# A change to a kernel

A Trainium2 kernel in Tile. Each change is traced through the code before it is run; then its result is given, and at the end why.

## The inputs

The reference program's inputs, by name, type and shape:

~~~text
x: float32 [1, 64, 64, 96]
L0_conv_in_proj_w: float32 [96, 384]
L0_conv_conv_w: float32 [192, 1, 3, 3]
L0_conv_conv_b: float32 [192]
L0_conv_x_proj_w: float32 [192, 38]
L0_conv_dt_proj_w: float32 [6, 192]
L0_conv_dt_proj_b: float32 [192]
L0_conv_A_log: float32 [192, 16]
L0_conv_D_skip: float32 [192]
L0_conv_out_proj_w: float32 [192, 96]
L0_conv_ln_g: float32 [192]
L0_conv_ln_b: float32 [192]
L1_conv_in_proj_w: float32 [384, 96]
L1_conv_conv_w: float32 [192, 1, 3, 3]
L1_conv_conv_b: float32 [192]
L1_conv_x_proj_weight: float32 [4, 38, 192]
L1_conv_dt_projs_weight: float32 [4, 192, 6]
L1_conv_dt_projs_bias: float32 [4, 192]
L1_conv_A_logs: float32 [4, 192, 16]
L1_conv_Ds: float32 [4, 192]
L1_conv_ln_gamma: float32 [192]
L1_conv_ln_beta: float32 [192]
L1_conv_out_proj_w: float32 [96, 192]
~~~

## The kernel

This version passes the check below. Parts that the changes do not touch are left out, as marked.

~~~python
from contextlib import ExitStack
from functools import partial
import concourse.bass as bass
import concourse.tile as tile
from concourse import mybir
from concourse._compat import with_exitstack
from concourse.masks import make_identity
F32 = mybir.dt.float32
BF16 = mybir.dt.bfloat16
AF = mybir.ActivationFunctionType
ALU = mybir.AluOpType
AX = mybir.AxisListType
PSUM = bass.MemoryType.PSUM
DRAM = bass.MemoryType.DRAM
HW = 64
L = HW * HW
DM = 96
DI = 192
NS = 16
NP = NS // 2
RK = 6
TC = 1024
HT = TC // 2
NCH = L // TC
SR = HT // HW
NEAR = 3 * HW
FEWER = ((64, 1, 2), (32, 2, NP))
GONE = -106.0
NB = 96
NX = 2 * NB + 2 * RK
NC = NB + 2 * RK + NS
V_CW, V_CB, V_G, V_B, V_D = 0, 9, 10, 11, 12
NV = 16
HALF = (slice(0, 64), slice(64, 128))
# ... lines 35 to 47 left out
):
    nc = tc.nc
    const = ctx.enter_context(tc.tile_pool(name="const", bufs=1))
    pers = ctx.enter_context(tc.tile_pool(name="pers", bufs=1))
    wts = ctx.enter_context(tc.tile_pool(name="wts", bufs=1))
# ... lines 53 to 56 left out
    def load_exp_ln():
        table("natural_log_exp_and_others")
    load_exp_ln()
    ident = const.tile([128, 128], F32, name="ident")
    make_identity(nc, ident)
    pos = const.tile([128, 128], F32, name="pos")
    nc.vector.memset(pos, 0.0)
    for half in HALF:
        nc.vector.memset(pos[half, half], 1.0 / DI)
    fold = const.tile([128, 128], F32, name="fold")
    for half in HALF:
        nc.vector.tensor_add(fold[:, half], ident[:, HALF[0]], ident[:, HALF[1]])
    fold2 = const.tile([128, 128], F32, name="fold2")
    nc.vector.tensor_scalar_mul(fold2, fold, 0.5)
    wide = []
    for h in range(2):
        t = const.tile([128, 128], F32, name=f"wide{h}")
        nc.vector.memset(t, 0.0)
        for half in HALF:
            nc.vector.tensor_copy(t[HALF[h], half], ident[HALF[h], HALF[h]])
        wide.append(t)
    one = const.tile([128, 1], F32, name="one")
# ... lines 79 to 101 left out
    u = [pers.tile([128, L // 2], F32, name=f"u{T}") for T in range(3)]
    y = [pers.tile([128, L // 2], F32, name=f"y{T}") for T in range(3)]
    carry = pers.tile([128, 3, NP], F32, name="carry")
    xs = dpool.tile([DM, L], F32, name="xs")
    szd = [dpool.tile([3, 128, L // 2], F32, name=f"szd{l}") for l in range(2)]
    xp = ExitStack()
    xT = xp.enter_context(tc.tile_pool(name="xT0", bufs=1)).tile([DM + 1, L], F32, name="xT0")
# ... lines 109 to 111 left out
    with tc.tile_pool(name="ld", bufs=8) as ld, tc.tile_pool(
        name="ldp", bufs=4, space=PSUM
    ) as ldp:
# ... lines 115 to 118 left out
        for g in range(8):
# ... lines 120 to 122 left out
            nc.scalar.copy(
# ... lines 124 to 128 left out
    def columns(t, h, cols):
        return t.rearrange("p (c r w) -> p w c r", c=NCH, w=HW)[:, cols]
    def of_columns(t, h):
        return t.rearrange("p (w c h r) -> p w c h r", c=NCH, h=2, r=SR)[:, :, :, h, :]
    def along(d, t):
        return t[:, ::-1] if d else t
    def scan_weights(l, p, queue):
        D = 1 + l
        lp = 2 * l + p
        w = swp.tile([128, 2, 3, NC], F32, tag=f"xw{p}", name=f"xw{lp}")
# ... lines 139 to 142 left out
        for d in range(D):
            r = slice(NB + RK * d, NB + RK * d + RK)
            rr = slice(RK * d, RK * d + RK)
            hi = slice(64 * d, 64 * d + 64)
            c0 = NB + 2 * RK + NS * d
            for half in HALF:
                for to, of in ((slice(0, NC - NS), slice(0, NC - NS)), (slice(NC - NS, NC), slice(c0, c0 + NS))):
                    queue.dma_start(
                        out=w[half, d, 0:2, to],
                        in_=xpw[lp, :, d, of].rearrange("(b p) c -> p b c", b=2),
                    )
                    queue.dma_start(out=w[half, d, 2, to], in_=xpw[lp, hi, 2, of])
                queue.dma_start(
                    out=v[r, d, 0:2, half], in_=dtw[lp, rr, d, :].rearrange("r (b p) -> r b p", b=2)
                )
                queue.dma_start(out=v[r, d, 2, half], in_=dtw[lp, rr, 2, hi])
                for b, (of, q) in enumerate(((HALF[0], d), (HALF[1], d), (hi, 2))):
                    queue.dma_start(
                        out=v[NC : NC + 1, d, b, half],
                        in_=alb[lp, of, q, NS : NS + 1].rearrange("p o -> o p"),
                    )
                queue.dma_start(
                    out=e[half, d, 0:2, :],
                    in_=alb[lp, :, d, :].rearrange("(b p) n -> p b n", b=2),
                )
                queue.dma_start(out=e[half, d, 2, :], in_=alb[lp, hi, 2, :])
        return w, v, (a, e, D)
    def layer_weights(l, queue):
        w = {"st": st[l], "next": st[1]}
        w["ipw"] = wts.tile([DM, 2 * DI], F32, name=f"ipw{l}")
        queue.dma_start(out=w["ipw"], in_=ipw[l])
        v = w["v"] = wts.tile([128, 3, NV], F32, name=f"v{l}")
        op = w["op"] = wts.tile([128, 3, DM], F32, name=f"op{l}")
        for half in HALF:
            queue.dma_start(out=v[half], in_=vec[l].rearrange("(b p) n -> p b n", b=3))
        for half in HALF:
            queue.dma_start(out=op[half], in_=opw[l].rearrange("(b p) n -> p b n", b=3))
        w["ds"] = wts.tile([128, 3], F32, name=f"ds{l}")
        nc.vector.reduce_sum(w["ds"], v[:, :, V_D : V_D + 4], axis=AX.X)
        return w
    def decays(am):
        for a, e, D in am:
            for h, half in enumerate(HALF):
                tc.keep_in_program_order(
                    nc.scalar.activation(a[half, 0, 0:D], e[half, 0:D, :, h:NS:2], AF.Exp)
                )
            nc.vector.tensor_scalar_mul(a[:, 1, 0:D], a[:, 0, 0:D], -0.5)
            nc.vector.tensor_scalar_mul(a[:, 0, 0:D], a[:, 0, 0:D], -1.0)
        return [a for a, e, D in am]
    def row_of(rows, m, dst):
        for h, half in enumerate(HALF):
            q = 2 * m + h
            nc.sync.dma_start(
                out=dst[half], in_=rows[q : q + 1, :].to_broadcast(dst[half].shape)
            )
    def both(dst, src, queue=nc.sync):
        for half in HALF:
            for h in range(2):
                queue.dma_start(out=dst[half, ..., h, :], in_=src[HALF[h]])
    class Ordered:
        def __init__(self, engine):
            self.engine = engine
        def __getattr__(self, name):
            op = getattr(self.engine, name)
            return lambda *args, **more: tc.keep_in_program_order(op(*args, **more))
    pe, act, dve, pool, sp = (
        Ordered(e) for e in (nc.tensor, nc.scalar, nc.vector, nc.gpsimd, nc.sync)
    )
    def near_scans(weights, ds):
        xw, dwb = (v[0] for v in weights[:2])
        WN = 4 * NEAR
        with ExitStack() as sc:
            once = sc.enter_context(tc.tile_pool(name="near", bufs=1, reuse_waits="tile"))
            nb = sc.enter_context(tc.tile_pool(name="nearb", bufs=2, reuse_waits="tile"))
            pps = sc.enter_context(tc.tile_pool(name="nearp", bufs=1, space=PSUM, reuse_waits="tile"))
            dram = sc.enter_context(tc.tile_pool(name="neard", bufs=1, space=DRAM))
            def parts(t):
                return t.rearrange("p (d w) -> p d w", w=NEAR)
            xd = once.tile([128, WN], F32, name="nxd")
            nc.gpsimd.memset(xd[96:128], 1.0)
            steady = once.tile([128, 2, NEAR], F32, name="steady")
            nc.gpsimd.memset(steady, 1.0)
            nc.gpsimd.memset(steady[:, :, 0:1], 0.0)
            kinds = ((NEAR, 0, 1),) + FEWER
            live = {}
            top = once.tile([128, len(kinds), 3, 4], F32, name="top")
            most = once.tile([128, len(kinds) + 1, 3], F32, name="most")
            flag = once.tile([1, 1], mybir.dt.int32, name="flag")
# ... lines 231 to 238 stand in the diff
                ps = live["mean", c] = live["mean"][:, c % 2]
                for T in range(3):
                    pe.matmul(
                        ps, average[:, T], u[T][:, HT * c : HT * (c + 1)],
                        start=(T == 0), stop=(T == 2),
                    )
            def centre(c):
                s, ps = slice(HT * c, HT * (c + 1)), live.pop(("mean", c))
                for T in range(3):
                    dve.scalar_tensor_tensor(
                        y[T][:, s], u[T][:, s], ds[:, T : T + 1], ps, ALU.mult, ALU.subtract
# ... lines 250 to 284 stand in the diff
            def stored(what, first):
                kept = {}
                for w in (NEAR, kinds[-1][0]):
                    rows = dram.tile([NS, 4 * w], F32, name=f"n{what}{w}")
                    rows = kept[w] = rows.rearrange("n (d w) -> n d w", w=w)
                    sp.dma_start(out=rows, in_=parts(xd[first : first + NS])[:, :, 0:w])
                return kept
            def fetched(what, kept, i):
                n, m0, m1 = kinds[i]
                t = once.tile([128, m1 - m0, 4, n], F32, name=f"n{what}b{n}")
                for h, half in enumerate(HALF):
                    if n in kept:
                        to, of = t[half], kept[n][2 * m0 + h : 2 * m1 : 2]
                    else:
                        to, of = t[half, 0], kept[NEAR][2 * m0 + h, :, 0:n]
                    (sp if what == "B" else pool).dma_start(
                        out=to, in_=of.unsqueeze(0).to_broadcast(to.shape)
                    )
                return t.rearrange("p n d w -> p (n d w)")
            rows = stored("B", 0)
            more = stored("C", NC - NS)
            B = [fetched("B", rows, i) for i in range(len(kinds))]
            cb = [fetched("C", more, i) for i in range(len(kinds))]
            pd = []
            for T in range(3):
                if T == 0:
                    yb = pps.tile([128, 2, 512], F32, tag="y", name="npd0")
                if T == 2:
                    yb = pps.tile([128, 2, 512], F32, tag="m", name="npd2")
                ps = yb[:, T % 2, 0 : 2 * NEAR]
                pd.append(ps)
                for h, half in enumerate(HALF):
                    pe.matmul(
# ... lines 318 to 323 stand in the diff
            w, ln, t, v, sums = (
                once.tile([128, 3, 2 * NEAR], F32, name=f"n{nm}")
                for nm in ("w", "ln", "t", "v", "sums")
            )
            dt, du = (
                once.tile([128, 3, 2, 2 * NEAR], F32, name=f"n{nm}") for nm in ("dt", "du")
            )
            for T in range(3):
                act.activation(w[:, T], pd[T], AF.Abs)
                act.activation(w[:, T], w[:, T], AF.Exp, scale=-1.0)
                act.activation(ln[:, T], w[:, T], AF.Ln, bias=one)
                act.activation(t[:, T], w[:, T], AF.Identity, bias=one)
                dve.scalar_tensor_tensor(v[:, T], pd[T], 0.0, ln[:, T], ALU.max, ALU.add)
                dve.scalar_tensor_tensor(
                    w[:, T], t[:, T], -1.0, w[:, T], ALU.add, ALU.subtract
                )
                dve.tensor_sub(v[:, T], v[:, T], w[:, T])
            tc.keep_in_program_order(nc.scalar.preload_act_table_set("exp_and_others"))
            def across(t, T):
                for h in range(2):
                    sp.dma_start(out=t[HALF[1 - h], T, h, :], in_=t[HALF[h], T, h, :])
            def steps_of(T):
                for h, half in enumerate(HALF):
                    act.copy(dt[half, T, h], v[half, T])
                    dve.tensor_mul(du[half, T, h], v[half, T], us[half, T, h])
                across(dt, T)
                across(du, T)
                dve.tensor_tensor_scan(
                    sums[:, T], steady.rearrange("p d w -> p (d w)"), v[:, T], 0.0,
                    ALU.mult, ALU.add,
                )
            def sums_of(T):
                for h, half in enumerate(HALF):
                    act.copy(S[half, T, h], sums[half, T])
                across(S, T)
            def four(t, T):
                return t[:, T].rearrange("p q (d w) -> p (q d) w", w=NEAR)
            def reach():
                for i, (n, m0, m1) in enumerate(kinds):
                    dve.tensor_mul(
                        top[:, i],
                        S.rearrange("p t q (d w) -> p t (q d) w", w=NEAR)[:, :, :, n - 1],
                        most[:, i, :].unsqueeze(2).to_broadcast([128, 3, 4]),
                    )
                dve.reduce_max(
                    most[:, len(kinds), 0:1], top.rearrange("p i a b -> p (i a b)"), axis=AX.X
                )
                live["most"] = pps.tile([128, 2, 512], F32, tag="j", name="nmost")[0:1, 0, 0:128]
                pe.transpose(live["most"], most[:, len(kinds), 0:1], ident)
            def reached():
                dve.reduce_max(most[0:1, len(kinds), 1:2], live.pop("most"), axis=AX.X)
                dve.tensor_scalar(flag, most[0:1, len(kinds), 1:2], GONE, None, ALU.is_le)
            units = [(T, ks) for T in range(3) for ks in ((0,), (1, 2))]
            units[4:] = units[:3:-1]
            def states(j):
                T, ks = units[j]
                o = 0
                for i in ks:
                    n, m0, m1 = kinds[i]
                    for m in range(m0, m1):
                        yield n, m, slice(o, o + 4 * n)
# ... lines 385 to 425 left out
            def scan(j):
# ... lines 427 to 429 left out
                b = pps.tile([128, 2, 512], F32, tag="m", name=f"nbw{j}")
# ... lines 431 to 434 left out
                for i in ks:
                    n, m0, m1 = kinds[i]
                    s = slice(o, o + 4 * n * (m1 - m0))
                    (dve if j == len(units) - 1 else pool).tensor_mul(hc[:, s], h[:, s], cb[i])
                    o = s.stop
            def add(j):
# ... lines 441 to 443 left out
                if first:
                    live["y"] = pps.tile([128, 2, 512], F32, tag="y", name=f"ny{T}")
                    live["done"] = 0
                blocks = live["y"].rearrange("p a b -> p (a b)")[:, 0 : 4 * NEAR].rearrange(
                    "p (k s w) -> p k s w", k=k, w=HW
                )
                for n, m, s in states(j):
                    w = min(n, HW)
# ... lines 452 to 454 left out
                    cuts = [0] + [c for c in (done // HW, 2) if 0 < c < n // w] + [n // w]
                    for r0, r1 in zip(cuts, cuts[1:]):
                        pe.matmul(
                            blocks[:, r0:r1, :, 0:w], fold2, of[:, r0:r1],
                            start=(r0 * HW >= done), stop=not first and (m in (0, NP - 1)),
# ... lines 460 to 463 left out
            def sum_up(T):
                ps = live.pop(("ps", T)).rearrange("p k s w -> p s k w")
                yT = y[T]
                nears = [
                    (yT[HALF[0], 0:NEAR], ps[HALF[0], 0]),
                    (yT[HALF[1], L // 2 - NEAR :][:, ::-1], ps[HALF[1], 1]),
                ]
                nears = [(to.rearrange("p (k w) -> p k w", w=HW), of) for to, of in nears]
                for h, half in enumerate(HALF):
                    for d, cols in enumerate((slice(0, k), slice(HW - k, HW))):
# ... lines 474 to 477 left out
                        nears.append((columns(yT[half], h, cols), of[:, :, :, h, :]))
                for to, of in nears:
                    dve.tensor_add(to, of, to)
            def near_views(T):
                half0, half1 = HALF
                w = y[T].rearrange("p (q w) -> p q w", w=HW)
                return [
                    (half0, slice(0, NEAR), w[:, 0:k]),
                    (half1, slice(0, NEAR), w[:, L // 2 // HW - k :]),
                    (slice(0, 128), slice(NEAR, NEAR + 32 * k), w[:, :, 0:k]),
                    (slice(0, 128), slice(NEAR + 32 * k, NEAR + 64 * k), w[:, :, HW - k :]),
                ]
            def near_mean(T):
                if T == 0:
                    live["mean"] = pps.tile([128, 2, 512], F32, tag="B", name="nmn")[:, 0]
                    pe.matmul(
                        live["mean"][:, 0 : 2 * NEAR], zeros, steady[0:1].rearrange("p d w -> p (d w)"),
                        start=True, stop=False, skip_group_check=True,
                    )
                for n, (rows, cols, of) in enumerate(near_views(T)):
                    pe.matmul(
                        live["mean"][rows, cols], pos[:, rows], of,
                        start=False, stop=(T == 2), skip_group_check=True,
                    )
            def near_centre(T):
                for n, (rows, cols, to) in enumerate(near_views(T)):
                    of = live["mean"][rows, cols].rearrange("p (q w) -> p q w", w=HW if n < 2 else k)
                    to = to[rows]
                    if n < 2:
                        to, of = to[:, :, k : HW - k], of[:, :, k : HW - k]
                    dve.tensor_sub(to, to, of)
# ... lines 509 to 560 left out
    def far_scans(weights):
        xw, dwb, (am, *_) = (v[0] for v in weights)
        with ExitStack() as sc:
            pre = sc.enter_context(tc.tile_pool(name="fpre", bufs=1))
            mn = sc.enter_context(tc.tile_pool(name="fmn", bufs=2))
            pps = sc.enter_context(tc.tile_pool(name="fps", bufs=1, space=PSUM))
# ... lines 567 to 571 left out
            halves = [slice(0, HT), slice(HT, TC)]
            load_exp_ln()
            def chunk(k, p, d, c):
                first = c == (NCH - 1 if d else 0)
                cols = TC // HW
                us = []
                for T in range(3):
                    ps = pps.tile([128, TC], F32, tag="m", name=f"fu{k}_{T}")
                    for h in range(2):
                        if p == 0:
                            nc.tensor.matmul(
                                ps[:, halves[h]], wide[h], u[T][:, HT * c : HT * (c + 1)],
# ... lines 584 to 586 left out
                        for q, s in enumerate(halves):
                            w0 = cols * c + cols // 2 * q
                            nc.tensor.matmul(
                                of_columns(ps[:, s], h), wide[h],
                                columns(u[T], h, slice(w0, w0 + cols // 2)), start=True, stop=True,
                            )
                    t = pre.tile([128, TC], F32, tag=f"us{T}", name=f"fus{k}_{T}")
                    nc.scalar.copy(t, ps)
                    us.append(t)
                ps = pps.tile([128, TC], F32, tag="m", name=f"fpj{k}")[0:NC]
                for s in halves:
                    for T in range(3):
                        nc.tensor.matmul(
                            ps[:, s], xw[0:64, 0, T, :], us[T][0:64, s],
                            start=(T == 0), stop=(T == 2),
                        )
                nc.scalar.copy(xd[0:NC], ps)
                C = dram.tile([NS, TC], F32, tag="C", name=f"fC{k}")
                nc.sync.dma_start(out=C, in_=xd[NC - NS : NC])
                B3 = pre.tile([NB, TC], BF16, tag="B3", name=f"fB3{k}")
                left = pre.tile([NB, TC], F32, tag="left", name=f"fleft{k}")
                nc.scalar.copy(B3, xd[0:NB])
                for r, of in ((32, xd), (64, xd), (64, left)):
                    q = slice(r, r + 32)
                    nc.gpsimd.tensor_sub(left[q], of[q], B3[q])
                    nc.gpsimd.tensor_copy(B3[q], left[q])
                for T in range(3):
                    ps = pps.tile([128, TC], F32, tag="m", name=f"fpd{k}_{T}")
                    for s in halves:
                        nc.tensor.matmul(
                            ps[:, s], dwb[96 : NC + 1, 0, T, :], xd[96 : NC + 1, s],
# ... lines 618 to 632 left out
                    nc.vector.tensor_mul(du, dt, us[T])
# ... lines 634 to 637 left out
                    nc.scalar.copy(sums[:, T : T + 1], along(d, S)[:, TC - 1 : TC])
                    yp = pps.tile([128, TC], F32, tag="y", name=f"fy{k}_{T}")
                    for m in range(NP):
# ... lines 641 to 645 left out
                        B = pps.tile([128, TC], F32, tag="B", name=f"fB{k}_{T}_{m}")
# ... lines 647 to 658 left out
                        nc.scalar.copy(carry[:, T, m : m + 1], along(d, h)[:, TC - 1 : TC])
# ... lines 660 to 664 left out
                    for h, half in enumerate(HALF):
                        if p == 0:
                            to, of = y[T][half, HT * c : HT * (c + 1)], yp[half, halves[h]]
                        else:
                            to = columns(y[T][half], h, slice(cols * c, cols * (c + 1)))
                            of = of_columns(yp[half], h)
                        nc.vector.tensor_add(to, of, to)
            for k, (p, d, c) in enumerate(GROUPS):
                chunk(k, p, d, c)
    def scans(weights, pps, ready, later):
        xw, dwb, _ = weights
# ... lines 676 to 684 left out
        with ExitStack() as sc:
# ... lines 686 to 691 left out
            halves = [slice(0, HT), slice(HT, TC)]
# ... lines 693 to 704 left out
            def spare(name, tag="v"):
                if tag[0] == "b":
                    return pps.tile([128, TC], F32, tag=tag, name=name)[:, 0:HT]
                return pps.tile([128, HT], F32, tag=tag, name=name)
            def views(t, c):
                k = SR // 2
                v = t.rearrange("p (r two w) -> p r two w", two=2, w=HW)[:, k * c : k * (c + 1)]
                def part(o):
                    return lambda s: s.rearrange("p (r two w) -> p r two w", two=2, w=HW)[:, :, o, :]
# ... lines 714 to 716 left out
            def prelude(k):
# ... lines 718 to 720 left out
                def turn(T):
                    t = pre.tile([128, HT // 2], F32, tag="turn", name=f"turn{k}_{T}")
                    v = views(u[T], c)[1][0]
                    t3 = t.rearrange("p (r w) -> p r w", w=HW)
                    act.copy(t3, v)
                    act.copy(v[:, :, ::-1], t3)
                def project(h):
                    ps = me["pj", h] = spare(f"pj{k}_{h}", tags[h])
                    for T in range(3):
                        pe.matmul(
                            ps[0:NC], xw[p][HALF[h], d, T, :], chunk(u[T], c)[HALF[h]],
                            start=(T == 0), stop=(T == 2),
                        )
                def projected(h):
                    act.copy(xd[0:NC, halves[h]], me["pj", h][0:NC])
                def first_part(h):
                    if h == 0:
                        me["B3"] = pre.tile([NB, TC], BF16, tag="B3", name=f"B3{k}", bufs=3)
                    act.copy(me["B3"][:, halves[h]], me["pj", h][0:NB])
                def less_part(h):
                    pe.matmul(
                        me["pj", h][0:NB], less, me["B3"][:, halves[h]],
                        start=False, stop=True, skip_group_check=True,
                    )
                def next_part(part, h):
                    q = slice(0, 64 - 32 * part)
                    act.copy(me["B3"][q, halves[h]], me["pj", h][q])
                def rows():
                    me["C"] = dram.tile([NS, TC], F32, tag="C", name=f"C{k}")
                    sp.dma_start(out=me["C"], in_=xd[NC - NS : NC])
# ... lines 751 to 757 left out
                def tokens_B_out():
                    t = me["BT"] = pre.tile([128, 8, NS], F32, tag="BT", name=f"BT{k}", bufs=2)
                    act.copy(
# ... lines 761 to 773 left out
                def tokens_du_out(e):
# ... lines 775 to 777 left out
                    act.copy(t, me["tu", e][:, 0:384].rearrange("p (b h c) -> p h b c", h=2, c=64))
                def delta(T):
                    def begin():
                        ps = me["pd", T] = spare(f"pd{k}_{T}", tags[2 + T])
                        for h, half in enumerate(HALF):
                            pe.matmul(
                                ps[half], dwb[p][96 : NC + 1, d, T, half],
                                xd[96 : NC + 1, halves[h]], start=True, stop=True,
# ... lines 786 to 884 left out
            ):
# ... lines 886 to 894 left out
                load_exp_ln()
                am.extend(decays(weights[2]))
# ... lines 897 to 934 left out
            def products(k):
# ... lines 936 to 940 left out
                for i, (slot, counts) in enumerate(turns):
# ... lines 942 to 946 left out
                    for s, count in enumerate(counts):
# ... lines 948 to 953 left out
            def product(k, i, e, h, n):
# ... lines 955 to 960 left out
                act.mul(
# ... lines 962 to 964 left out
            def in_psum(c, ready):
                r = ready["r", c] = pps.tile([128, HT], F32, tag="y0", name=f"r{c}")
                act.copy(r, chunk(u[0], c))
            def early_norms():
                steps = []
                squares = [chunk(u[T], 0) for T in range(3)]
                for c, lead, at, end in ((3, 0, 3, 9), (2, 4, 9, 15), (1, 12, 15, 21)):
                    me, mean = {}, chunk(u[1], c)
                    def average(me, c, of, T, what):
                        if T == 0:
                            me[what] = spare(f"{what}{c}")
                        pe.matmul(me[what], pos, of[T], start=(T == 0), stop=(T == 2))
                    def keep(me, mean):
                        act.copy(mean, me["em"])
# ... lines 979 to 986 left out
                    for T in range(3):
                        steps += [
                            (lead + T, partial(average, me, c, of, T, "em")),
                            (at + 2 * T, partial(centre, T, c, mean)),
                            (at + 2 * T + 1, partial(square, T, c)),
                            (end + T, partial(average, me, c, squares, T, "ev")),
                        ]
                    steps += [(lead + 2.5, partial(keep, me, mean)), (end + 2.5, partial(root, me, c))]
                me, of = {}, [chunk(y[T], 0) for T in range(3)]
                for T, at in enumerate((24, 26, 28)):
                    steps += [(at, partial(average, me, 0, of, T, "em"))]
                steps += [(28, lambda: ready.update(mean=me["em"]))]
                steps += [(23.2, partial(in_psum, 3, ready))]
# ... lines 1000 to 1007 left out
            def fetch_c(k, m):
                cb = state[k]["C", m] = mn.tile([128, TC], F32, tag="cb", name=f"cb{k}_{m}")
                for h, half in enumerate(HALF):
# ... lines 1011 to 1016 left out
            def stage_B(j):
                k, T, m = units[j]
                ps = live["b", j] = pps.tile([128, TC], F32, tag=f"b{j % 2}", name=f"b{j}")
# ... lines 1020 to 1023 left out
            def stage_t(j):
                k, T, m = units[j]
                ps = live["b", j] = pps.tile([128, TC], F32, tag="b1", name=f"b{j}")
# ... lines 1027 to 1053 left out
            def stage_k(j):
                k, T, m = units[j]
                p, d, c = GROUPS[k]
                if c != (NCH - 1 if d == 0 else 0):
                    act.copy(carry[:, T, m : m + 1], along(d, live["h", j])[:, TC - 1 : TC])
# ... lines 1059 to 1062 left out
            def stage_r(j):
# ... lines 1064 to 1066 left out
                if m == 0:
                    ps = live["y", T] = pps.tile([128, HT], F32, tag=f"y{T}", name=f"ys{j}")
                    parts = [(chunk(y[T], c), lambda s: s)] if (p, d) != (1, 0) else views(y[T], c)
                    for q, (view, f) in enumerate(parts):
                        pe.matmul(f(ps), ident, view, start=(q == 0), stop=False)
                ps = live["y", T]
                for h, half in enumerate(HALF):
# ... lines 1074 to 1076 left out
            def stage_y(j):
                k, T, m = units[j]
                p, d, c = GROUPS[k]
                if m == NP - 1:
                    ps = live.pop(("y", T))
                    parts = [(chunk(y[T], c), lambda s: s)] if (p, d) != (1, 1) else views(y[T], c)
                    for view, f in parts:
                        act.copy(view, f(ps))
            steps = [
                (PER * (k - 1) + slot, n, step)
                for k in range(len(GROUPS)) for n, (slot, step) in enumerate(prelude(k))
            ]
            steps += [(at, len(steps) + n, step) for n, (at, step) in enumerate(early_norms())]
# ... lines 1090 to 1112 left out
    def start_y(mul, ds, T, s=slice(0, L // 2)):
        mul(y[T][:, s], u[T][:, s], ds[:, T : T + 1])
    def head(l, xT, w):
        ipw_s, v, ds = w["ipw"], w["v"], w["ds"]
        with ExitStack() as sc:
# ... lines 1118 to 1120 left out
            pad = [cv.tile([128, NCH, SR + 2, HW + 2], F32, name=f"pad{l}_{b}") for b in range(3)]
            for t in pad:
                pool.memset(t[:, :, :, 0:1], 0.0)
                pool.memset(t[:, :, :, HW + 1 : HW + 2], 0.0)
                pool.memset(t[HALF[0], 0, 0, 1 : HW + 1], 0.0)
                pool.memset(t[HALF[1], NCH - 1, SR + 1, 1 : HW + 1], 0.0)
            diag = cv.tile([128, 9, 128], F32, name=f"diag{l}")
            for k in range(9):
                act.mul(diag[:, k, :], ident, v[:, 2, V_CW + k : V_CW + k + 1])
# ... lines 1130 to 1132 left out
            W2 = HW + 2
# ... lines 1134 to 1153 left out
            def project(b, c):
                ps = live["in", b, c] = room(f"in{l}_{b}_{c}", (c + c // 2) % 2)
                for h, half in enumerate(HALF):
# ... lines 1157 to 1161 left out
            def padded(b, c):
                copy = dve.tensor_copy if (b, c) == (1, 2) else act.copy
                copy(
                    pad[b][:, c, 1 : SR + 1, 1 : HW + 1],
                    live.pop(("in", b, c)).rearrange("p (r w) -> p r w", w=HW),
                )
            def borders(b):
                t, n = pad[b], NCH - 1
                row = slice(1, HW + 1)
                h0, h1 = HALF
# ... lines 1172 to 1175 left out
            def gate(b, c):
                ps = live["z", b, c] = room(f"z{l}_{b}_{c}", c % 2)
                for h, half in enumerate(HALF):
# ... lines 1179 to 1191 left out
            def source(b, s, i, j):
                return pad[b][:, s, i : i + SR, j : j + HW]
            def silu(b, cut, of):
                act.activation(
                    u[b][:, cut].rearrange("p (c r w) -> p c r w", r=SR, w=HW), of(), AF.Silu,
                    bias=v[:, b, V_CB : V_CB + 1],
                )
            def whole(of):
                return live.pop(of).rearrange("p (c r w) -> p c r w", c=1, w=HW)
            def tap_pe(b, c, k):
                if k == 0:
                    live["cp", c] = room(f"cp{l}_{b}_{c}", c % 2)
                i, j = taps[k]
                pe.matmul(
                    live["cp", c].rearrange("p (r w) -> p r w", w=HW), diag[:, 3 * i + j, :],
                    source(b, c, i, j), start=(k == 0), stop=(k == 8),
                )
            def tap_dve(b, c, k):
                i, j = taps[k]
                o, n = i * W2 + j, 1 if b == 2 else 2
                if k == 0:
                    live["acc", b, c] = cvp.tile(
                        [128, 3 * HT], F32, tag="acc", name=f"acc{l}_{b}_{c}", bufs=2
                    )[:, 0 : n * SR * W2]
                acc = live["acc", b, c]
                acc = acc.rearrange("p (c t) -> p c t", c=n)[:, :, 0 : SR * W2 - 2]
                of = pad[b].rearrange("p c r w -> p c (r w)")[:, c : c + n, o : o + SR * W2 - 2]
                wk = weight(b, i, j)
                if k == 0:
                    dve.tensor_scalar_mul(acc, of, wk)
                else:
                    dve.scalar_tensor_tensor(acc, of, wk, acc, ALU.mult, ALU.add)
            def tap_act(b, c, k):
                t = cw.tile(
                    [128, HT], F32, tag="tap" if k else "sum", name=f"tap{l}_{b}_{c}_{k}",
                    bufs=3 if k else 2,
                )
                live["tap" if k else "sum", b, c, k] = t
                act.mul(t.rearrange("p (r w) -> p r w", w=HW), source(b, c, *taps[k]), weight(b, *taps[k]))
            def tap_pool(b, c, k):
                acc = live["sum", b, c, 0]
                pool.tensor_add(acc, acc, live.pop(("tap", b, c, k)))
            steps = []
            def at(t, step, *args):
                steps.append((t, len(steps), partial(step, *args)))
            t = 2.5
            for b in (1, 0, 2):
                for c in (2, 3, 1, 0) if b == 1 else (3, 2, 0, 1):
                    at(t, project, b, c)
                    at(t + 1.6, padded, b, c)
                    t += 1.15
                at(t + 0.5, borders, b)
            for c, k0, k1 in ((3, 0, 3), (2, 0, 3), (3, 3, 9), (2, 3, 9)):
                for k in range(k0, k1):
                    at(t, tap_pe, 2, c, k)
# ... lines 1247 to 1252 stand in the diff
                    at(t + 1.3, gated, b, c)
                    t += 1.06
            t = 6.3
            for b, c, k0, k1 in (
                (1, 2, 0, 3), (1, 0, 0, 3), (1, 2, 3, 9), (1, 0, 3, 9), (0, 0, 0, 9), (2, 0, 0, 9)
            ):
                n = 1 if b == 2 else 2
                for k in range(k0, k1):
                    at(t, tap_dve, b, c, k)
                    t += 0.77 if b == 2 else 1.33
                if k1 == 9:
                    at(
                        t + 0.1, silu, b, slice(HT * c, HT * (c + n)),
                        lambda b=b, c=c: live.pop(("acc", b, c)).rearrange(
                            "p (c r w) -> p c r w", r=SR, w=W2
                        )[:, :, :, 0:HW],
                    )
            t = 10.6
            for b, c, k0, k1 in (
                (0, 3, 0, 3), (0, 2, 0, 3), (0, 3, 3, 9), (0, 2, 3, 9), (2, 1, 0, 9)
            ):
                for k in range(k0, k1):
                    at(t - 1.5, tap_act, b, c, k)
                    if k:
                        at(t + 0.01, tap_pool, b, c, k)
                        t += 1.29
                if k1 == 9:
                    at(t + 0.1, silu, b, slice(HT * c, HT * (c + 1)), partial(whole, ("sum", b, c, 0)))
            for _, _, step in sorted(steps, key=lambda at: at[:2]):
                step()
            return [
                partial(start_y, pool.tensor_scalar_mul, ds, b, slice(HT * c, HT * (c + 2)))
                for b, c in ((1, 2), (1, 0), (2, 2), (0, 2), (0, 0), (2, 0))
            ]
    def centre_all():
        with tc.tile_pool(name="fmean", bufs=2, space=PSUM) as ps:
            for c in range(NCH):
                cut = slice(HT * c, HT * (c + 1))
                pm = ps.tile([128, HT], F32, tag="m", name=f"fm{c}")
                for T in range(3):
                    nc.tensor.matmul(pm, pos, y[T][:, cut], start=(T == 0), stop=(T == 2))
                for T in range(3):
                    nc.vector.tensor_sub(y[T][:, cut], y[T][:, cut], pm)
    def tail(l, w, xT):
        op, v = w["op"], w["v"]
        with ExitStack() as sc:
            fin = sc.enter_context(tc.tile_pool(name=f"fin{l}", bufs=3, reuse_waits="tile"))
            fps = sc.enter_context(tc.tile_pool(name=f"fps{l}", bufs=2, space=PSUM, reuse_waits="tile"))
            order = range(NCH - 1, -1, -1)
            sz, live = {}, {}
            for c in order:
# ... lines 1304 to 1308 left out
                cut = slice(TC * c, TC * (c + 1))
                sp.dma_start(out=xT[:, cut], in_=xs[:, cut])
            def at(c):
                return slice(HT * c, HT * (c + 1))
# ... lines 1313 to 1316 left out
            def variance(c):
                pv = live["v", c] = fps.tile([128, HT], F32, tag="v", name=f"v_{l}_{c}")
                for T in range(3):
                    pe.matmul(pv, pos, live.pop(("sq", c, T)), start=(T == 0), stop=(T == 2))
# ... lines 1321 to 1341 left out
            def project(c):
                po = live["o", c] = fps.tile([DM, 2, HT], F32, tag="o", name=f"o{l}_{c}")
                for T in range(3):
                    for h, half in enumerate(HALF):
# ... lines 1346 to 1358 left out
            load_exp_ln()
# ... lines 1360 to 1376 left out
    def last_tail(w, xT, pps, ready):
        op, v = w["op"], w["v"]
        with ExitStack() as sc:
# ... lines 1380 to 1383 left out
            def cut(c):
                return slice(HT * c, HT * (c + 1))
# ... lines 1386 to 1388 left out
            for c in order:
                for T in blocks:
                    sp.dma_start(out=sz[c, T], in_=szd[1][T, :, cut(c)])
                xc = slice(TC * c, TC * (c + 1))
# ... lines 1393 to 1402 left out
            def variance():
                ps = live["var"] = pps.tile([128, HT], F32, tag="v", name="var0")
                for T in blocks:
                    pe.matmul(ps, pos, live["sq", T], start=(T == 0), stop=(T == 2))
            def root(c):
                r = live["r", c] = pps.tile([128, HT], F32, tag="y0", name=f"r{c}")
                if c:
                    act.copy(r, u[0][:, cut(c)])
# ... lines 1411 to 1420 left out
            def scaled(c, T):
                if c == 3:
                    if T != 1:
                        live["q3"] = pps.tile([128, TC], F32, tag="b1", name=f"q{c}{T}")
                    q = live["q3"][:, cut(T % 2)]
                else:
                    q = pps.tile([128, HT], F32, tag=f"y{1 + T % 2}", name=f"q{c}{T}")
# ... lines 1428 to 1445 left out
            def project(c):
                po = pps.tile([128, TC], F32, tag=f"b{1 - c % 2}", name=f"o{c}")[0:DM]
                po = live["o", c] = po.rearrange("p (h t) -> p h t", h=2)
                for T in blocks:
                    for h, half in enumerate(HALF):
# ... lines 1451 to 1458 left out
            def tokens(c):
                for h in range(2):
                    g = 2 * c + h
                    pt = pps.tile([128, HT], F32, tag="y0" if g == 1 else "v", name=f"t{g}")
                    pt = pt[:, 0 : 4 * DM].rearrange("p (j c) -> p j c", j=4)
                    for j in range(4):
                        t = slice(g * HT + 128 * j, g * HT + 128 * (j + 1))
                        pe.transpose(pt[:, j], xT[:, t], ident[0:DM, 0:DM])
                    ob = fin.tile([128, 4, DM], F32, tag="ob", name=f"ob{g}", bufs=4)
                    (dve.tensor_copy if g == 1 else act.copy)(ob, pt)
# ... lines 1469 to 1474 left out
            for T in (0, 1):
                gated(3, T)
            scaled(3, 2)
            root(2)
            gated(3, 2)
            scaled(2, 0)
            gated(2, 0)
            pool_scaled(2, 2)
            affine(2, 2)
            pool_scaled(1, 2)
            pool_gated(2, 2)
            project(3)
            for T in blocks:
                centre(T)
                square(T)
            affine(1, 2)
            scaled(2, 1)
            root(1)
            gated(2, 1)
            pool_scaled(1, 1)
            pool_gated(1, 2)
            variance()
            add(3)
            affine(1, 1)
            pool_gated(1, 1)
            scaled(1, 0)
            root(0)
            gated(1, 0)
            project(2)
            tokens(3)
            pool_scaled(0, 2)
            affine(0, 2)
            pool_gated(0, 2)
            for T in (0, 1):
                scaled(0, T)
            for T in (0, 1):
                gated(0, T)
            project(1)
            add(2)
            tokens(2)
            project(0)
            add(1)
            tokens(1)
            add(0)
            tokens(0)
    ahead = {}
    def look_ahead():
        ahead["w"] = layer_weights(1, sp)
        ahead["sw"] = [scan_weights(1, 1, sp)]
    def look_further():
        ahead["sw"] = [scan_weights(1, 0, sp)] + ahead["sw"]
    for l in range(2):
        w = ahead.pop("w") if l else layer_weights(0, nc.sync)
        sw = list(zip(*(ahead.pop("sw") if l else [scan_weights(0, 0, nc.sync)])))
        later = head(l, ones, w)
        xp.close()
        if l:
            sums = ctx.enter_context(
                tc.tile_pool(name="pps", bufs=1, space=PSUM, reuse_waits="tile")
            )
            ready = {}
            scans(sw, sums, ready, later)
        else:
            covered = near_scans(sw, w["ds"])
            with tc.If(covered < 1):
                for T in range(3):
                    start_y(nc.scalar.mul, w["ds"], T)
                far_scans(sw)
                centre_all()
        xp = ExitStack()
        xT = xp.enter_context(tc.tile_pool(name=f"xT{l + 1}", bufs=1, reuse_waits="tile")).tile(
            [DM + 1, L], F32, name=f"xT{l + 1}"
        )
        if not l:
            nc.gpsimd.memset(xT[DM : DM + 1], 1.0)
        ones, xT = xT, xT[0:DM]
        last_tail(w, xT, sums, ready) if l else tail(l, w, xT)
    xp.close()
def _packed(inputs):
    import numpy as np
    a = {k: np.asarray(v) for k, v in inputs.items()}
    f = np.float32
    c0, c1 = (lambda n: a["L0_conv_" + n]), (lambda n: a["L1_conv_" + n])
    ipw = np.stack([c0("in_proj_w"), c1("in_proj_w").T])
    opw = np.stack([c0("out_proj_w"), c1("out_proj_w").T])
    vec = np.zeros((2, DI, NV), f)
    for l, (c, g, b) in enumerate(((c0, "ln_g", "ln_b"), (c1, "ln_gamma", "ln_beta"))):
        vec[l, :, V_CW : V_CW + 9] = c("conv_w").reshape(DI, 9)
        vec[l, :, V_CB] = c("conv_b")
        vec[l, :, V_G] = c(g)
        vec[l, :, V_B] = c(b)
    vec[0, :, V_D : V_D + 4] = c0("D_skip")[:, None]
    vec[1, :, V_D : V_D + 4] = c1("Ds").T
    def direction(l, k):
        if l == 0:
            return c0("x_proj_w"), c0("dt_proj_w"), c0("A_log"), c0("dt_proj_b")
        return (
            c1("x_proj_weight")[k].T,
            c1("dt_projs_weight")[k].T,
            c1("A_logs").reshape(4, DI, NS)[k],
            c1("dt_projs_bias")[k],
        )
    xpw = np.zeros((4, 128, 3, NX), f)
    dtw = np.zeros((4, 2 * RK, 3, 128), f)
    alb = np.zeros((4, 128, 3, NS + 1), f)
    lo, hi = slice(0, 128), slice(128, DI)
    for l in range(2):
        for p in range(2):
            for d in range(2):
                xw, dw, al, bi = direction(l, 2 * p + d)
                for T, rows, ch in ((d, lo, lo), (2, slice(64 * d, 64 * d + 64), hi)):
                    o = xpw[2 * l + p, rows, T]
                    for r in range(3):
                        o[:, 32 * r + NS * d : 32 * r + NS * d + NS] = xw[ch, RK : RK + NS]
                        k = NB + 2 * RK + 32 * r + NS * d
                        o[:, k : k + NS] = xw[ch, RK + NS :]
                    o[:, NB + RK * d : NB + RK * d + RK] = xw[ch, :RK]
                    dtw[2 * l + p, RK * d : RK * d + RK, T, rows] = dw[:, ch]
                    alb[2 * l + p, rows, T, :NS] = al[ch]
                    alb[2 * l + p, rows, T, NS] = bi[ch]
    gavg = np.kron(np.eye(32), np.full((3, 3), 1.0 / 3.0)).astype(f)
    return {
        "x": a["x"].reshape(L, DM), "ipw": ipw, "opw": opw, "vec": vec, "xpw": xpw,
        "dtw": dtw, "alb": alb, "gavg": gavg,
    }
def kernel(**inputs):
# ... lines 1601 to 1613 left out
    args.append(nc.dram_tensor("out_0_dram", (L, DM), F32, kind="ExternalOutput").ap())
# ... lines 1615 to 1617 left out
    return r.results[0]["out_0_dram"].reshape(1, HW, HW, DM)
~~~

## The check

Each version is built for the chip and then run in the instruction-level simulator with its race detector on. The run must end, and the outputs must be finite and agree with the reference within bounds. A version can fail by a data race, a semaphore race, a deadlock, NaN or inf, wrong values, a read of memory that it has not written, or a refusal by the build. The simulator fills memory that was never written with NaN and refuses most reads of bytes that still belong to an earlier tile. Tile gives a tile its slot at its first write; tiles of one tag take their slots in the order in which the code first writes them, while other ready work may be reordered; a deadlock over slots is found when the kernel is built.

## Change 1, to the kernel above

~~~diff
--- before.py
+++ after.py
@@ -231,8 +231,6 @@
             zeros = once.tile([1, 128], F32, name="zeros")
             nc.gpsimd.memset(zeros, 0.0)
             average = once.tile([128, 3, 128], F32, name="average")
-            for T in range(3):
-                act.mul(average[:, T], pos, ds[:, T : T + 1])
             def mean(c):
                 if c % 2:
                     live["mean"] = pps.tile([128, 2, 512], F32, tag="B", name=f"nm{c}")
@@ -250,35 +248,33 @@
                     )
             us = S = once.tile([128, 3, 2, 2 * NEAR], F32, name="nus")
             k = NEAR // HW
+            pj = pps.tile([128, 2, 512], F32, tag="j", name="npj")[0:NC, :, 0 : 2 * NEAR]
+            def outer(h, t):
+                if h:
+                    return t[:, L // 2 - NEAR :][:, ::-1]
+                return t[:, 0:NEAR]
+            def side(t, h, o):
+                if o:
+                    return columns(t, h, slice(HW - k, HW))[:, ::-1, ::-1, ::-1]
+                return columns(t, h, slice(0, k))
+            where = [
+                (pj[:, 0, NEAR * h : NEAR * (h + 1)], h, partial(outer, h)) for h in range(2)
+            ] + [
+                (
+                    of_columns(pj[:, 1, NEAR * o : NEAR * (o + 1)], 1 - h if o else h), h,
+                    partial(lambda t, h, o: side(t, h, o), h=h, o=o),
+                )
+                for o in range(2) for h in range(2)
+            ]
+            for to, h, of in where:
+                for T in (1, 0, 2):
+                    pe.matmul(
+                        to, xw[HALF[h], 0, T, :], of(u[T])[HALF[h]],
+                        start=(T == 1), stop=(T == 2),
+                    )
+            load_exp_ln()
             for T in range(3):
-                ps = pps.tile([128, 2, 512], F32, tag="ymB"[T], name=f"nu{T}")
-                pe.matmul(
-                    ps[:, 0, 0:NEAR], wide[0], u[T][:, 0:NEAR], start=True, stop=True
-                )
-                pe.matmul(
-                    ps[:, 0, NEAR : 2 * NEAR], wide[1], u[T][:, L // 2 - NEAR :][:, ::-1],
-                    start=True, stop=True,
-                )
-                for h in range(2):
-                    pe.matmul(
-                        of_columns(ps[:, 1, 0:NEAR], h), wide[h],
-                        columns(u[T], h, slice(0, k)), start=True, stop=True,
-                    )
-                    pe.matmul(
-                        of_columns(ps[:, 1, NEAR : 2 * NEAR], 1 - h), wide[h],
-                        columns(u[T], h, slice(HW - k, HW))[:, ::-1, ::-1, ::-1],
-                        start=True, stop=True,
-                    )
-                for q, copy in enumerate((act.copy, dve.tensor_copy)):
-                    copy(us[:, T, q], ps[:, q, 0 : 2 * NEAR])
-            pj = pps.tile([128, 2, 512], F32, tag="j", name="npj")[0:NC, :, 0 : 2 * NEAR]
-            for T in range(3):
-                for q in range(2):
-                    pe.matmul(
-                        pj[:, q], xw[HALF[q], 0, T, :], us[HALF[q], T, q],
-                        start=(T == 0), stop=(T == 2),
-                    )
-            load_exp_ln()
+                act.mul(average[:, T], pos, ds[:, T : T + 1])
             xq = xd[0:NC].rearrange("p (q w) -> p q w", q=2)
             act.copy(xq[:, 0], pj[:, 0])
             dve.tensor_copy(xq[:, 1], pj[:, 1])
@@ -318,6 +314,27 @@
                         ps[half], dwb[96 : NC + 1, 0, T, half],
                         xd[96 : NC + 1, 2 * NEAR * h : 2 * NEAR * (h + 1)], start=True, stop=True,
                     )
+            for T in range(3):
+                ps = pps.tile([128, 2, 512], F32, tag="BjB"[T], name=f"nu{T}")
+                pe.matmul(
+                    ps[:, 0, 0:NEAR], wide[0], u[T][:, 0:NEAR], start=True, stop=True
+                )
+                pe.matmul(
+                    ps[:, 0, NEAR : 2 * NEAR], wide[1], u[T][:, L // 2 - NEAR :][:, ::-1],
+                    start=True, stop=True,
+                )
+                for h in range(2):
+                    pe.matmul(
+                        of_columns(ps[:, 1, 0:NEAR], h), wide[h],
+                        columns(u[T], h, slice(0, k)), start=True, stop=True,
+                    )
+                    pe.matmul(
+                        of_columns(ps[:, 1, NEAR : 2 * NEAR], 1 - h), wide[h],
+                        columns(u[T], h, slice(HW - k, HW))[:, ::-1, ::-1, ::-1],
+                        start=True, stop=True,
+                    )
+                for q, copy in enumerate((dve.tensor_copy, dve.tensor_copy)):
+                    copy(us[:, T, q], ps[:, q, 0 : 2 * NEAR])
             am = decays(weights[2])[0]
             for i, (n, m0, m1) in enumerate(kinds):
                 dve.reduce_max(most[:, i, :], am[:, 0, 0, :, m0:m1], axis=AX.X)
@@ -1247,6 +1264,7 @@
                     t += 0.95
                 if k1 == 9:
                     at(t + 0.3, silu, 2, slice(HT * c, HT * (c + 1)), partial(whole, ("cp", c)))
+            t += 0 if l else 5.5
             for b in range(3):
                 for c in range(NCH):
                     at(t, gate, b, c)
~~~

### Trace

1. Hunks in diff order.
 - 231: the three `act.mul(average...)` writes leave their place after `average` is made.
 - 250, removed part: the `nu{T}` spreads (tags y, m, B) and the projection from `us`.
 - 250, added part: `outer`, `side`, `where`, a projection into `pj` (tag j, two banks) straight from `u`. `load_exp_ln()` follows it, then `average`.
 - 318: the `nu{T}` spreads return after the `npd` matmuls with tags B, j, B. Both copies into `us` are on `dve`.
 - 1247: gate steps of layer 0 start 5.5 later in the sort key.

2. `average`: who writes it before `mean(c)` reads it? `act.mul(average[:, T], pos, ds[:, T : T + 1])` now stands after `load_exp_ln()`. `mean` is only defined above that line, and its calls are not printed. The `act` wrapper keeps program order, and Tile adds the wait from the write to any matmul traced later. Nothing printed calls `mean` earlier.

3. Shapes of the new projection. NEAR = 192, HW = 64, k = 3, SR = 8, NC = 96 + 12 + 16 = 124. `pj` is [124, 2, 384]; each `[.., 512]` F32 row is 2048 bytes, one bank, so `pj[:, 0]` and `pj[:, 1]` are different banks.
 - `where` entries 0 and 1: `to` is `pj[:, 0, 0:192]` with h = 0, then `pj[:, 0, 192:384]` with h = 1. `outer` gives 192 columns each time.
 - Entries 2 to 5: `of_columns` splits 192 as w=3, c=4, h=2, r=8 and picks one h, which is [124, 3, 4, 8]. `side` gives [.., 3, 4, 8], sliced to 64 partitions. For o = 1 the source is reversed and lands in half `1 - h`, as the removed `wide[h]` line did. Counts agree at 96 columns.
 - The partials bind h and o by keyword, so late binding is not a problem.

4. Are the values the same? The old code spread `u[T][HALF[h]]` onto both halves with `wide[h]`, then contracted with `xw[HALF[q]]`. The new code contracts `u[T][HALF[h]]` with `xw[HALF[h]]`. `scan_weights` loads `w[half, d, 0:2, to]` and `w[half, d, 2, to]` for each `half` from the same source, so both halves of `xw` are equal. The sum runs over T in 1, 0, 2 with `start=(T == 1)` and `stop=(T == 2)`, matching that order. Arithmetic agrees.

5. Accumulation bits. Each entry finishes its three matmuls before the next starts. A start clears the bits of the whole bank on the quadrants it writes but not the data, so the finished groups keep their sums. This closes on the loop nesting `for to, h, of in where: for T in (1, 0, 2)`.

6. Which rows of the array does each matmul use, and which bank does it write? The stationary operand is `xw[HALF[h], 0, T, :]` and the moving one `of(u[T])[HALF[h]]`, with K = 64.
 - Entry 0: partitions 0 to 63, row tile at 0, writing bank 0 of `pj` over output partitions 0 to 123.
 - Entry 1: partitions 64 to 127, row tile at 64, writing bank 0 of `pj` over the same output partitions.
 - Entries 2 to 5: row tiles 0, 64, 0, 64, all writing bank 1.
So from entry 0 with T = 2 to entry 1 with T = 1, two neighbouring PE instructions use different row tiles and write one bank in the same four quadrants, at columns 0:192 and 192:384.

7. Does something order that pair? The PSUM page of the Trainium skill says that different row tiles may not access one bank at the same time, that the hardware does not arbitrate, and that software must synchronise them; measured, it raises a collision or gives silently wrong sums. Disjoint columns do not help, because the rule goes by bank and quadrant. The TensorE page says matmuls in distinct row groups run concurrently, with starts about 4 ns apart. `pe` only keeps program order on one queue, which is issue order and orders no bank access between row tiles. Tile gives a pair of TensorE instructions queue order only; it adds no semaphore for the two row tiles of one tile.

8. Did the removed code have the same hazard? It wrote `pj[:, q]` from `xw[HALF[q], 0, T, :]`, so bank 0 saw only the lower row tile and bank 1 only the upper. In `project(h)` of `scans` each h has its own `spare` tile. `far_scans` uses `xw[0:64]` only. The `npd` matmuls contract from partition 96 for both halves, one row tile. The change removes the separation.

9. Could dependencies space the pair apart anyway? Entry 1 reads `u[1]`, the same tile entry 0 began with, and `xw`, already loaded. There is no read of PSUM between entries; the first is `act.copy(xq[:, 0], pj[:, 0])` after the loop. All operands are ready, so the pair runs back to back. The finding stands on every schedule, five times in the loop.

10. The moved spreads. `nu0` takes B, `nu1` takes j after `npj` is read by the two `xq` copies, and `nu2` takes B after the copies of `nu0`. These copies are on `dve` in program order and need only matmuls issued before `nu2`. The `npd` tiles hold y and m meanwhile, so no ring of waits appears. `us` is read later, in `steps_of`. `wide` contracts all 128 rows, so both banks of each `nu` see one row tile. `dve` reads PSUM and writes SBUF, which is legal.

11. The gate shift. `t += 0 if l else 5.5` adds 5.5 for layer 0 only, and each `gated` still follows its `gate` by 1.3. `room` and its tags are not printed, so nothing rests on them. The shift moves whole pairs later in the order.

12. Weighing. Values, shapes, accumulation bits and printed slot waits close. The unsynchronised pair of row tiles in bank 0 of `npj`, then in bank 1, stays open and occurs early in layer 0, before any wrong number could be compared. The forecast is that the race detector reports a PSUM bank conflict between the h = 0 and h = 1 projection matmuls.

Verdict before the run: it fails with a data race (chance of passing: 8 in 100).

### Result

The version failed with a data race.

~~~text
PsumBankConflict: PSUM bank conflict (core 0): PE WRITE(npj_604) and the earlier PE WRITE(npj_604) both use PSUM bank 0, partitions 0-31, and nothing orders them: the earlier instruction is PE instruction #104 and engine PE is only synchronized with PE instructions through #101. PSUM collision: two Tensor Engine matmuls from different row tiles (stationary operands at SBUF partitions 0 and 64, tiling mode 64x128) write the same PSUM bank quadrant (partitions 0-123 and 0-123) without ordering. The PE array runs different row tiles of one tiling mode concurrently; on trn2 this is NRT error 1004 (PSUM_COLLISION) at 4 or more fp32 columns per matmul and silently wrong sums at 1-2 columns.
Prior Instruction I-607 :  PE Matmult wait:S[DMAHW1_49]>=48 out=[dt.float32@npj_604_set:[[1024, 124], [1, 192]]] in=[dt.float32@u2_111_set:[[2048, 64], [1, 192]], dt.float32@xw0_218_set+248:[[744, 64], [1, 124]]] start_tensor_calc=False stop_tensor_calc=True tile_size=(64, 128) tile_position=(0, 0) 
Current Instruction I-608 :  PE Matmult wait:S[DMAHW1_49]>=64 out=[dt.float32@npj_604_set+192:[[1024, 124], [1, 192]]] in=[dt.float32@u1_110_set+133119:[[2048, 64], [-1, 192]], dt.float32@xw0_218_set+47740:[[744, 64], [1, 124]]] start_tensor_calc=True stop_tensor_calc=False tile_size=(64, 128) tile_position=(64, 0) 
~~~

## Trying a fix

Steps 6 and 7 found it: I-607 is entry 0 at T = 2 (`u2`, tile_position (0, 0)), I-608 is entry 1 at T = 1 (`u1`, position (64, 0), output +192), both in bank 0 of `npj_604`. Here each row tile can get its own bank, and the copies into `xq` must then restore the column order.

~~~diff
--- before.py
+++ after.py
@@ -259,8 +259,8 @@
                 return columns(t, h, slice(0, k))
             where = [
-                (pj[:, 0, NEAR * h : NEAR * (h + 1)], h, partial(outer, h)) for h in range(2)
+                (pj[:, h, 0:NEAR], h, partial(outer, h)) for h in range(2)
             ] + [
                 (
-                    of_columns(pj[:, 1, NEAR * o : NEAR * (o + 1)], 1 - h if o else h), h,
+                    of_columns(pj[:, h, NEAR : 2 * NEAR], 1 - h if o else h), h,
                     partial(lambda t, h, o: side(t, h, o), h=h, o=o),
                 )
@@ -277,6 +277,12 @@
                 act.mul(average[:, T], pos, ds[:, T : T + 1])
             xq = xd[0:NC].rearrange("p (q w) -> p q w", q=2)
-            act.copy(xq[:, 0], pj[:, 0])
-            dve.tensor_copy(xq[:, 1], pj[:, 1])
+            for h, copy in enumerate((act.copy, dve.tensor_copy)):
+                copy(xq[:, 0, NEAR * h : NEAR * (h + 1)], pj[:, h, 0:NEAR])
+                for o in range(2):
+                    slot = 1 - h if o else h
+                    copy(
+                        of_columns(xq[:, 1, NEAR * o : NEAR * (o + 1)], slot),
+                        of_columns(pj[:, h, NEAR : 2 * NEAR], slot),
+                    )
             def stored(what, first):
                 kept = {}
~~~

Bank `h` now sees only row tile 64h. Its side region takes slot h for o = 0 and slot 1 - h for o = 1, so the two never overlap. The six copies cover 2 * 192 + 4 * 96 = 768 columns of `xd`, each bank read by one engine. No PSUM is added. The risks are the strided views in the copies, and a fault behind this one in the moved spreads or in the gate shift, whose `room` is not printed. Chance of passing: 85 in 100.

The patched version passed the check.

The run confirms that the conflict is gone; it was not run on a chip. The patch cures the fault: the projection straight from `u` stays, and its two row tiles write separate banks with no order added between them. It gives up the two copies of 384 columns for six smaller ones. The printed lines show no other place to mend. No run tested the moved spreads or the gate shift alone.

## Why change 1 failed

The PSUM page of the Trainium skill and the message give the rule: matmuls of different row tiles of one tiling mode may not write one bank and quadrant unordered. The wait that the later instruction carries is on a DMA semaphore, and it does not order the pair. Before the change, `pj[:, q]` took its rows from `HALF[q]`, one row tile per bank.

A chip would be harmed too: at 192 columns the message and the skill page give error 1004.

The trace in hindsight. The forecast was right, and by the real cause. Steps 6 and 7 decided it.

Step 5 says that each entry finishes its three matmuls before the next starts; that is issue order only, since by step 7 the two row tiles run concurrently. Step 9 is false once and unsupported once. "five times in the loop" should be four: entries 0-1 in bank 0, and 2-3, 3-4, 4-5 in bank 1, since 1-2 changes bank. "`xw`, already loaded" and "All operands are ready" are not supported: I-607 carries a wait for `S[DMAHW1_49]>=48` and I-608 for `>=64`.

The result answers the question of step 7: the checker found no order. Step 11 left `room` open, and step 2 the calls of `mean`, both on left-out lines. No second fault was named, and the patched version passed with the moved spreads and the gate shift in place.

To carry over. When a change makes matmuls of different row tiles, such as those at SBUF partitions 0 and 64, write one PSUM tile, list row tile, bank and quadrants for each pair that nothing orders. Disjoint columns and queue order do not separate two row tiles of one tiling mode in one bank and quadrant.
